# A change to a kernel

A Trainium2 kernel in raw Bass. Each change is traced through the code before it is run; then its result is given, and at the end why.

## The inputs

From the reference program:

~~~python
kernel_name = 'mk_seq_preln_d1_jaxref_r4_6215c9'
~~~

The reference program's inputs, by name, type and shape:

~~~text
L0_attn_x: float32 [8, 1024, 256]
L0_attn_in_proj_w: float32 [1024, 256]
L0_attn_conv_w: float32 [512, 512, 4]
L0_attn_conv_b: float32 [512]
L0_attn_dt_w: float32 [512, 512]
L0_attn_dt_b: float32 [512]
L0_attn_A_log: float32 [512, 16]
L0_attn_D: float32 [512]
L0_attn_B_w: float32 [16, 512]
L0_attn_C_w: float32 [16, 512]
L0_attn_out_w: float32 [256, 512]
L0_ffn_gate_w: float32 [8, 256]
L0_ffn_w_gate: float32 [8, 256, 352]
L0_ffn_w_up: float32 [8, 256, 352]
L0_ffn_w_down: float32 [8, 352, 256]
L0_ffn_sw_gate: float32 [256, 352]
L0_ffn_sw_up: float32 [256, 352]
L0_ffn_sw_down: float32 [352, 256]
L0_ffn_shared_gate_w: float32 [1, 256]
~~~

## The kernel

This version passes the check below. Parts that the changes do not touch are left out, as marked.

~~~python
from contextlib import ExitStack
import concourse.bass as bass
from concourse import mybir
F32 = mybir.dt.float32
F32R = mybir.dt.float32r
I32 = mybir.dt.int32
U32 = mybir.dt.uint32
ALU = mybir.AluOpType
ACT = mybir.ActivationFunctionType
AX = mybir.AxisListType
BATCH, SEQ, DM = 8, 1024, 256
DI, NS, TAPS = 512, 16, 4
EXPERTS, HID = 8, 352
TOK = BATCH * SEQ
P = 128
TC = 256
CHUNKS = TOK // TC
PER_SEQ = SEQ // TC
NT = TC // P
KM = DM // P
# ... lines 21 to 25 left out
PICKS = 2
TILE = TC
CAP = TOK + TILE
TILES = TOK * PICKS // TILE + EXPERTS
XG_ROWS = EXPERTS * CAP + TILE
OUT_ROWS = TOK + TILE
HALO = TAPS - 1
NEAR = 4
PIECES = NS // NEAR
THRING = 2 * HB
VRING = 8
# ... lines 37 to 41 left out
ROW = DM + 4
ID_COL, W_COL = DM, DM + 1
LN_EPS, STATE_EPS, DT_MIN, DT_MAX, CLIP = 1e-5, 1e-6, 1e-4, 1.0, 5.0
CLIP_EXP = 0.006737946999085467
EVACS, PROJ_USES, POST_USES = 8, 10, 6
HEAD = 1
class Chunk:
    def __init__(self, pair, par):
        self.pair, self.par = pair, par
        self.index = pair * 2 + par
    def plus(self, n):
        k = self.par + n
        return Chunk(self.pair + k // 2, k % 2)
    def fixed(self):
        return isinstance(self.index, int)
def wait(eng, sem, value):
    if not isinstance(value, int) or value > 0:
        eng.wait_ge(sem, value)
# ... lines 60 to 63 left out
def build(nc, x, wx, wconv, wz, wdt, wbc, wout, conv_b, dt_b, d_skip, a_log, wgate, wgu, wd, out):
# ... lines 65 to 67 left out
    b_scratch = nc.dram_tensor("b_scratch", [2, NS, TC], F32, kind="Internal").ap()
    ctx = ExitStack()
    with ctx:
        def sb(name, shape, dt=F32):
            return ctx.enter_context(nc.sbuf_tensor(name, shape, dt))
        def sem(name):
            return ctx.enter_context(nc.semaphore(name))
        w_gu = sb("w_gu", [P, KM, 2 * HID])
        w_dn = sb("w_dn", [P, HB, DM])
        w_conv = [sb(f"w_conv{i}", [P, TAPS, KM, DI], F32R) for i in range(2)]
# ... lines 78 to 80 left out
        w_out = sb("w_out", [P, KD, DM])
# ... lines 82 to 95 left out
        eps_col = sb("eps_col", [P, 1])
        neg_half = sb("neg_half", [P, NT])
        iota_i = sb("iota_i", [P, EXPERTS], I32)
        iota_f = sb("iota_f", [P, EXPERTS])
        halo_zero = sb("halo_zero", [P, KM, HALO])
        mask = sb("mask", [P, 1])
        x_in = [sb(f"x_in{i}", [P, NT, DM]) for i in range(2)]
        p_st = sb("p_st", [P, NT, 6])
# ... lines 104 to 109 stand in the diff
        dtu = [sb(f"dtu{i}", [P, KD, TC]) for i in range(2)]
        zs = [sb(f"zs{i}", [P, NT, DI]) for i in range(2)]
        c_tok = [sb(f"c_tok{i}", [P, NT, NS]) for i in range(2)]
        acc = [sb(f"acc{i}", [P, NT, DI]) for i in range(2)]
        b_all = [sb(f"b_all{i}", [P, NEAR, TC]) for i in range(2)]
        room = sb("room", [P, VRING + RING + 2, KD, TC])
        v = [room[:, i, :, :] for i in range(VRING)]
        da = [room[:, VRING + i, :, :] for i in range(RING)]
        dt = [room[:, VRING + RING + i, :, :] for i in range(2)]
        aid = [sb(f"aid{i}", [P, DI]) for i in range(2)]
        carry = sb("carry", [P, NS, KD])
        yT = sb("yT", [P, KD, TC])
        x_res = sb("x_res", [P, NT, DM])
        x1 = [sb(f"x1_{i}", [P, NT, DM]) for i in range(2)]
        o_st = sb("o_st", [P, NT, 6])
# ... lines 125 to 130 stand in the diff
        top = sb("top", [P, NT, 8])
        top_i = sb("top_i", [P, NT, 8], U32)
        top_f = sb("top_f", [P, NT, 2])
        r_in = sb("r_in", [P, 2, NT])
        r_exp = sb("r_exp", [P, 2, NT])
        r_den = sb("r_den", [P, 2, NT])
        r_w = sb("r_w", [P, 2, NT])
        w_sh = [sb(f"w_sh{i}", [P, NT]) for i in range(2)]
        w_second = [sb(f"w_second{i}", [P, NT]) for i in range(2)]
        hot = sb("hot", [P, PICKS, NT, EXPERTS])
        sel = sb("sel", [P, NT, EXPERTS])
        row_of = sb("row_of", [P, NT, EXPERTS])
        picked = sb("picked", [P, PICKS, NT, EXPERTS])
        dest_f = sb("dest_f", [P, PICKS * NT])
        dest = [sb(f"dest{i}", [P, PICKS * NT], U32) for i in range(2)]
# ... lines 146 to 160 left out
        parts = [("t_gu", KM, 2 * HID), ("t_dn", HB, DM), ("xt", NT, ROW), ("xtT", KM, TILE), ("yt", NT, DM)]
        assert max(2 * sum(k * n for _, k, n in parts), KD * (TAPS * DI + DM) + KM * DI) <= (VRING + RING + 2) * KD * TC
# ... lines 163 to 170 left out
        raw_z = late[:, KD * (TAPS * DI + DM):KD * (TAPS * DI + DM) + KM * DI].rearrange("p (k i) -> p k i", k=KM)
        raw_conv = late[:, 0:KD * TAPS * DI].rearrange("p (m t j) -> p m t j", m=KD, t=TAPS)
        raw_x = late[:, KD * TAPS * DI:KD * (TAPS * DI + DM)].rearrange("p (m i) -> p m i", m=KD)
        ids = [sb(f"ids{i}", [P, NT], U32) for i in range(2)]
        wts = [sb(f"wts{i}", [P, NT]) for i in range(2)]
        hid = sb("hid", [P, THRING, TC])
        up = sb("up", [P, 2, TC])
# ... lines 178 to 192 left out
        x_loaded = [sem(f"x_loaded{i}") for i in range(2)]
        res_loaded = sem("res_loaded")
        b_written = sem("b_written")
        b_loaded = [sem(f"b_loaded{i}") for i in range(2)]
        mask_done = sem("mask_done")
        norm_step = sem("norm_step")
        p_var_ready = sem("p_var_ready")
        p_rstd_ready = sem("p_rstd_ready")
# ... lines 201 to 207 stand in the diff
        zt_ready = sem("zt_ready")
        zs_done = sem("zs_done")
        dt_ready = sem("dt_ready")
        dtu_ready = sem("dtu_ready")
        da_ready = sem("da_ready")
        v_mul = sem("v_mul")
        v_ready = sem("v_ready")
# ... lines 215 to 226 left out
        o_var_ready = sem("o_var_ready")
        o_rstd_ready = sem("o_rstd_ready")
        xn2_ready = sem("xn2_ready")
# ... lines 230 to 233 left out
        scat_done = [sem(f"scat_done{i}") for i in range(2)]
# ... lines 235 to 255 left out
        NORM_STEPS = 2 * NT
        POST_STEPS = 1 + 2 * NT + (2 * NT + 1 + PICKS * NT) + 5 + (NT + 2) + 1
# ... lines 258 to 267 left out
        def run(body):
            body.start()
            c0 = Chunk(0, 0)
            body(c0, None, c0.plus(1), c0.plus(2))
            with body.eng.Fori(0, (CHUNKS - 4) // 2) as i:
                for c in (Chunk(i, 1), Chunk(i, 1).plus(1)):
                    body(c, c.plus(-1), c.plus(1), c.plus(2))
            for n in range(CHUNKS - 3, CHUNKS + 1):
                c = Chunk(n // 2, n % 2)
# ... lines 277 to 279 left out
            for par in range(2):
                body.tile(Chunk(0, par), False)
            with body.eng.Fori(1, TILES // 2 - 1) as i:
                for par in range(2):
                    body.tile(Chunk(i, par), False)
            for par in range(2):
                body.tile(Chunk(TILES // 2 - 1, par), par == 1)
        def counted(t):
            return Chunk(t.pair + CHUNKS // 2, t.par)
# ... lines 289 to 293 left out
        def _(sp):
            def sp_wait(sem_, value):
                wait(sp, sem_, value)
                sp.sem_inc(sp_settled, 1)
            def load_x(c):
                sp_wait(pr_ready, c.plus(-2).index * PROJ_USES + 1)
                sp.dma_start(x_in[c.par][:, :, :], x_v[c.index, :, :, :]).then_inc(x_loaded[c.par], 16)
# ... lines 301 to 308 left out
            def load_b(c, p):
                sp_wait(b_written, c.index * 16 + 16)
                sp_wait(v_mul, c.index * NS + NEAR * (p - 1))
                src = b_scratch[c.par, NEAR * p:NEAR * (p + 1), :].rearrange("n t -> (n t)") \
                    .partition_broadcast(P)
                sp.dma_start(b_all[p % 2][:, :, :].rearrange("p n t -> p (n t)"), src) \
                  .then_inc(b_loaded[p % 2], 16)
            def store(c):
                sp_wait(mix_done, c.index + 1 + HEAD)
                sp.dma_start(out_v[c.index, :, :, :], x1[c.par][:, :, :]).then_inc(x1_stored[c.par], 16)
            class Body(Phases):
                eng = sp
                def start(self):
                    for i in range(2):
                        sp.sem_inc(x1_stored[i], 16)
                    load_x(Chunk(0, 0))
                    load_x(Chunk(0, 1))
# ... lines 326 to 338 left out
                    write_b(Chunk(0, 0))
                    load_b(Chunk(0, 0), 0)
                    load_b(Chunk(0, 0), 1)
                def __call__(self, scan, post, proj, norm):
                    if norm:
                        load_x(norm)
# ... lines 345 to 354 left out
                def before_tiles(self):
# ... lines 356 to 360 left out
                    for i in range(2):
                        sp.wait_ge(scat_done[i], CHUNKS // 2 * PICKS * NT * 16 + 16)
                    self.load_tokens(Chunk(0, 0))
# ... lines 364 to 384 left out
        def _(pe):
# ... lines 386 to 390 left out
            def proj_norm(c):
                pe.wait_ge(xn_ready, c.index * NT + NT)
                wait(pe, evac, c.index * EVACS - 1)
                transposes(pr_bank[0], [x_in[c.par][:, k, b * P:(b + 1) * P] for b in range(KM) for k in range(NT)]) \
                    .then_inc(pr_ready, 1)
            def proj_conv(c, half, j):
                pe.wait_ge(evac, c.index * EVACS + 1)
                col = (2 * half + j) * P
                for x_part, w_part in PASSES:
                    if x_part:
                        pe.wait_ge(xn_low, c.index + 1)
                    for n, (t, b) in enumerate((t, b) for t in range(TAPS) for b in range(KM)):
                        last = mm(pr_bank[1 - half][:, j * TC:(j + 1) * TC], w_conv[w_part][:, t, b, col:col + P],
                                  xnT[x_part][:, b, t:t + TC], start=(n == 0 and (x_part, w_part) == PASSES[0]),
                                  stop=(n == TAPS * KM - 1 and (x_part, w_part) == PASSES[-1]))
                if j == 1:
                    last.then_inc(pr_ready, 1)
            def proj_dt(c, half):
                pe.wait_ge(evac, c.index * EVACS + 3)
                for j in range(2):
                    col = (2 * half + j) * P
                    for b in range(KD):
                        last = mm(pr_bank[1 - half][:, j * TC:(j + 1) * TC], w_dt[:, b, col:col + P],
                                  uT[:, b, :], start=(b == 0), stop=(b == KD - 1))
                last.then_inc(pr_ready, 1)
            def proj_bc(c):
                pe.wait_ge(evac, c.index * EVACS + 4)
                for b in range(KD):
                    mm(pr_bank[1][0:NS, 0:TC], w_bc[:, b, 0:NS], uT[:, b, :], start=(b == 0), stop=(b == KD - 1))
                for k in range(NT):
                    for b in range(KD):
                        last = mm(pr_bank[1][:, TC + k * NS:TC + (k + 1) * NS], uT[:, b, k * P:(k + 1) * P],
                                  w_bc[:, b, NS:2 * NS], start=(b == 0), stop=(b == KD - 1))
                last.then_inc(pr_ready, 1)
            def proj_z(c, k):
                pe.wait_ge(evac, c.index * EVACS + 5 + k)
                for n, (b, (x_part, w_part)) in enumerate((b, q) for b in range(KM) for q in PASSES):
                    last = mm(pr_bank[k][:, :], xnT[x_part][:, b, HALO + k * P:HALO + (k + 1) * P],
# ... lines 429 to 436 left out
            def state_transpose(c, n):
                pe.wait_ge(half_ready, halves(c, n + 1))
                for k in range(NT):
                    wait(pe, taken[k], c.index * NS + n)
                    transposes(tr_bank[k], [v[n % VRING][:, b, k * P:(k + 1) * P] for b in range(KD)]) \
                        .then_inc(tr_ready, 1)
            def post_y(c, h):
                pe.wait_ge(y_ready, c.index + 1)
                wait(pe, o_free, c.index * POST_USES + h + HEAD)
# ... lines 446 to 449 left out
            def post_out(c):
                pe.wait_ge(o_free, c.index * POST_USES + 2 + HEAD)
                for k in range(NT):
                    for b in range(KD):
                        last = mm(o_bank[:, k * DM:(k + 1) * DM], yT[:, b, k * P:(k + 1) * P], w_out[:, b, :],
                                  start=(b == 0), stop=(b == KD - 1))
                last.then_inc(o_ready, 1)
            def post_norm(c):
                pe.wait_ge(xn2_ready, c.index * NT + NT)
                pe.wait_ge(o_free, c.index * POST_USES + 3 + HEAD)
                transposes(o_bank, [xn2[c.par][:, k, b * P:(b + 1) * P] for b in range(KM) for k in range(NT)]) \
# ... lines 461 to 475 left out
            def gate_up(c, u, w, xT, tiled):
# ... lines 477 to 483 left out
                for g in range(2):
                    col = g * HID + u * P
                    for b in range(KM):
                        last = mm(bank[0:rows, g * TC:(g + 1) * TC], w[:, b, col:col + rows], xT[:, b, :],
                                  start=(b == 0), stop=(b == KM - 1))
                last.then_inc(gu_ready, 1)
            def down(c, w, tiled):
                pe.wait_ge(h_ready, c.index * UNITS + HB + 1 + HEAD)
                pe.wait_ge(mix_done, c.index + HEAD)
                for k in range(NT):
                    for m in range(HB):
                        rows = HROWS[m]
                        last = mm(dn_bank(tiled)[:, k * DM:(k + 1) * DM],
# ... lines 497 to 499 left out
            def tile_transpose(t):
                pe.wait_ge(xt_loaded[t.par], t.pair * 16 + 16)
# ... lines 502 to 515 left out
            class Body(Phases):
                eng = pe
                def start(self):
                    pe.sem_inc(dn_ready, 1 + HEAD)
                    pe.wait_ge(w_raw, 16 * RAW_LOADS)
                    for t in range(TAPS):
# ... lines 522 to 526 left out
                    pe.wait_ge(comp_done, TAPS * KM + 1)
                    pe.wait_ge(low_done, TAPS * KM + 1)
# ... lines 529 to 531 left out
                    proj_norm(Chunk(0, 0))
                    for slot in range(NS):
                        project(Chunk(0, 0), slot)
                    proj_norm(Chunk(0, 1))
                def __call__(self, scan, post, proj, norm):
                    for slot in range(NS):
# ... lines 538 to 553 left out
                        if norm and slot == NS - 1:
                            proj_norm(norm)
# ... lines 556 to 560 left out
                def before_tiles(self):
                    tile_transpose(Chunk(0, 0))
                def tile(self, t, last):
                    c = counted(t)
                    pe.wait_ge(o_free, CHUNKS * POST_USES + t.index + 1 + HEAD)
                    pe.wait_ge(gu_loaded[t.par], t.pair * 16 + 16)
# ... lines 567 to 570 left out
                    if not (t.fixed() and t.index == 0):
# ... lines 572 to 575 left out
                def tile_down(self, t):
                    pe.wait_ge(dn_loaded[t.par], t.pair * 16 + 16)
# ... lines 578 to 580 left out
        def _(act):
            af = nc.scalar.activation
            def decays(c, n):
                if n == 0:
                    act.wait_ge(dt_ready, c.index + 1)
                wait(act, half_ready, halves(c, n - RING + 1))
                for b in range(KD):
                    last = af(da[n % RING][:, b, :], dt[c.par][:, b, :], ACT.Exp, scale=neg_a[:, b, n:n + 1])
                last.then_inc(da_ready, 1)
            def add_eps(c, n, h):
                act.wait_ge(v_mul, c.index * NS + n + 1)
                wait(act, half_ready, bank_free(c, n, h))
                af(v_slot(n, h)[:, :], v[n % VRING][:, 2 * h:2 * h + 2, :].rearrange("p b t -> p (b t)"), ACT.Identity,
                   bias=eps_col[:, 0:1]).then_inc(v_ready, 1)
            def keep_last(c, n):
                act.wait_ge(half_ready, halves(c, n + 1))
                src = v[n % VRING][:, :, TC - 1]
                if c.par:
                    if n == 0:
                        act.wait_ge(mask_done, c.pair + 1)
                    af(carry[:, n, :], src, ACT.Copy, scale=mask[:, 0:1]).then_inc(carry_done, 1)
                else:
                    af(carry[:, n, :], src, ACT.Copy).then_inc(carry_done, 1)
            def aid_product(c, n):
                i = n - AIDED[0]
                act.wait_ge(tr_ready, c.index * NS * NT + NT * n + NT)
                wait(act, aid_added, c.index * len(AIDED) + i - 1)
                af(aid[i % 2][:, :], tr_bank[1][:, :], ACT.Copy, scale=c_tok[c.par][:, 1, n:n + 1]) \
# ... lines 609 to 626 stand in the diff
                done = c.index * PROJ_USES
                if slot in (2, 4):
                    h = slot // 2 - 1
                    act.wait_ge(pr_ready, done + 2 + h)
                    for j in range(2):
                        b = 2 * h + j
                        last = af(uT[:, b, :], pr_bank[1 - h][:, j * TC:(j + 1) * TC], ACT.Identity,
                                  bias=vec[:, 0, b:b + 1])
                    last.then_inc(evac, 1)
                if slot == 7:
                    for h in range(2):
                        act.wait_ge(pr_ready, done + 4 + h)
                        for j in range(2):
                            b = 2 * h + j
                            last = af(dt[c.par][:, b, :], pr_bank[1 - h][:, j * TC:(j + 1) * TC], ACT.Sigmoid,
                                      bias=vec[:, 1, b:b + 1])
                        last.then_inc(evac, 1)
                if slot == 8:
                    act.wait_ge(pr_ready, done + 6)
                    wait(act, b_written, c.index * 16)
                    af(b_row[:, :], pr_bank[1][0:NS, 0:TC], ACT.Copy).then_inc(b_ready, 1)
                    af(c_tok[c.par][:, :, :], pr_bank[1][:, TC:TC + NT * NS].rearrange("p (k n) -> p k n", k=NT),
                       ACT.Copy).then_inc(evac, 1)
                if slot in (9, 10):
                    k = slot - 9
                    act.wait_ge(pr_ready, done + 7 + k)
                    wait(act, y_ready, c.index - 1)
                    af(zs[c.par][:, k, :], pr_bank[k][:, :], ACT.Tanh, scale=0.5).then_inc(zt_ready, 1)
                if slot in (14, 15):
                    k = slot - 14
                    act.wait_ge(pr_ready, done + 9 + k)
                    af(acc[c.par][:, k, :], pr_bank[k][:, :], ACT.Copy).then_inc(evac, 1)
            def finish(c, slot):
                if slot in (1, 2):
                    h = slot - 1
# ... lines 662 to 667 stand in the diff
                if slot == 9:
                    act.wait_ge(r_in_ready, c.index * 2 + 2)
                    af(r_exp[:, :, :], r_in[:, :, :], ACT.Exp).then_inc(r_exp_ready, 1)
            def gate(c, u, tiled):
                rows = HROWS[u]
                bank = gu_bank(c, u, tiled)
                act.wait_ge(gu_ready, c.index * UNITS + u + 1)
                act.wait_ge(dn_ready, c.index + HEAD)
                af(hid[0:rows, hid_slot(c, u), :], bank[0:rows, 0:TC], ACT.Tanh, scale=0.5).then_inc(th_ready, 1)
                act.wait_ge(h_ready, c.index * UNITS + u + HEAD)
                af(up[0:rows, (c.par + u) % 2, :], bank[0:rows, TC:2 * TC], ACT.Copy).then_inc(up_ready, 1)
            class Body(Phases):
                eng = act
                def start(self):
                    act.sem_inc(up_ready, 1 + HEAD)
                    act.wait_ge(w_early, 16 * EARLY_LOADS)
                    af(a_exp[:, :, :], a_raw[:, :, :], ACT.Exp).then_inc(a_exp_done, 1)
                    for n in range(TAPS * KM):
                        act.wait_ge(comp_mm, n + 1)
                        af(w_conv[0][:, n // KM, n % KM, :], banks[n][:, :], ACT.Copy).then_inc(comp_done, 1)
# ... lines 688 to 693 stand in the diff
                    take_normed(Chunk(0, 1))
                    for n in range(DECAY_LEAD):
                        decays(Chunk(0, 0), n)
                    for n, h in ((0, 0), (0, 1), (1, 0)):
                        add_eps(Chunk(0, 0), n, h)
                def __call__(self, scan, post, proj, norm):
                    def ahead(n):
                        return (None, 0) if not scan else (scan, n) if n < NS else (proj, n - NS)
                    for slot in range(NS):
                        c, n = ahead(slot + 1)
                        if c:
                            add_eps(c, n, 1)
                        if scan and slot - 1 in AIDED:
                            aid_product(scan, slot - 1)
                        if post:
# ... lines 709 to 714 stand in the diff
                        c, n = ahead(slot + 2)
                        if c:
                            add_eps(c, n, 0)
                        if scan:
                            keep_last(scan, slot)
                        c, n = ahead(slot + DECAY_LEAD)
                        if c:
                            decays(c, n)
                        if norm and slot == NS - 1:
                            take_normed(norm)
                def before_tiles(self):
                    self.turned(Chunk(0, 0))
                def turned(self, t):
                    act.wait_ge(o_ready, CHUNKS * POST_USES + t.index + 1)
                    af(xtT[t.par], o_bank[:, :].rearrange("p (b t) -> p b t", b=KM), ACT.Copy).then_inc(o_free, 1)
                def tile(self, t, last):
# ... lines 731 to 735 left out
                    if not (t.fixed() and t.index == 0):
# ... lines 737 to 740 left out
                def tile_out(self, t):
                    act.wait_ge(dn_ready, counted(t).index + 2 + HEAD)
                    if not (t.fixed() and t.pair == 0):
                        act.wait_ge(sent[t.par], t.pair * NT * 16)
                    act.wait_ge(ids_ready, t.index + 1)
                    for k in range(NT):
                        last = af(yt[t.par][:, k, :], dn_bank(True)[:, k * DM:(k + 1) * DM], ACT.Copy,
                                  scale=wts[t.par][:, k:k + 1])
# ... lines 749 to 753 left out
        def _(pool):
            def b_times_dtu(c, n):
# ... lines 756 to 760 left out
                wait(pool, tr_ready, c.index * NS * NT + NT * (n - VRING + 1))
                wait(pool, carry_done, c.index * NS + n - VRING + 1)
                row = b_all[piece % 2][:, n % NEAR:n % NEAR + 1, :].to_broadcast([P, KD, TC])
                nc.gpsimd.tensor_tensor(out=v[n % VRING][:, :, :], in0=dtu[c.par][:, :, :], in1=row, op=ALU.mult) \
                    .then_inc(v_mul, 1)
            def aid_sum(c, n):
                i = n - AIDED[0]
                pool.wait_ge(aid_ready, c.index * len(AIDED) + i + 1)
                pool.wait_ge(taken[1], c.index * NS + n)
# ... lines 770 to 778 stand in the diff
                pool.sem_inc(pool_settled, 1)
                for k in range(NT):
                    m = n * NT + k
                    nc.gpsimd.indirect_dma_start(
                        out=xg[:, :], out_offset=bass.IndirectOffsetOnAxis(ap=dest[c.par][:, m:m + 1], axis=0),
                        in_=xn2[c.par][:, k, :], in_offset=None).then_inc(scat_done[c.par], 16)
            def hidden(c, u):
# ... lines 786 to 789 left out
                nc.gpsimd.tensor_tensor(out=block_, in0=block_, in1=up[0:rows, (c.par + u) % 2, :], op=ALU.mult) \
                    .then_inc(h_ready, 1)
            class Body(Phases):
                eng = pool
                def start(self):
# ... lines 795 to 800 left out
                    nc.gpsimd.memset(halo_zero[:, :, :], 0.0).then_inc(pool_const, 1)
                    nc.gpsimd.memset(mask[:, :], 0.0).then_inc(pool_const, 1)
                    nc.gpsimd.memset(zeros[:, :, :], 0.0).then_inc(pool_const, 1)
                    nc.gpsimd.memset(xn2[0][:, :, DM:ROW], 0.0)
                    nc.gpsimd.memset(xn2[1][:, :, DM:ROW], 0.0)
# ... lines 806 to 814 left out
                    nc.gpsimd.iota(iota_i[:, :], pattern=[[1, EXPERTS]], base=0, channel_multiplier=0) \
                        .then_inc(pool_const, 1)
                    nc.gpsimd.memset(neg_half[:, :], -0.5).then_inc(pool_const, 1)
                    pool.wait_ge(pool_const, 11)
                    for i in range(2):
                        pool.dma_start(xg[EXPERTS * CAP + i * P:EXPERTS * CAP + (i + 1) * P, :], zeros[:, i, :]) \
                            .then_inc(scat_done[i], 16)
# ... lines 822 to 828 stand in the diff
                    for n in range(MUL_LEAD):
                        b_times_dtu(Chunk(0, 0), n)
                def __call__(self, scan, post, proj, norm):
                    for slot in range(NS):
                        n = slot + MUL_LEAD
                        if scan and n < NS:
                            b_times_dtu(scan, n)
                        if scan and proj and n >= NS:
                            b_times_dtu(proj, n - NS)
# ... lines 838 to 846 stand in the diff
                        if post and slot == 11:
                            scatter(post, 0)
                        if post and slot == 15:
                            scatter(post, 1)
                def before_tiles(self):
                    for i in range(2):
                        pool.wait_ge(x1_stored[i], 16 * (CHUNKS // 2) + 16)
                    pool.wait_ge(dump_zero, 16 * NT)
                def tile(self, t, last):
                    hidden(counted(t), 0)
                    hidden(counted(t), 1)
                    if not (t.fixed() and t.index == 0):
# ... lines 859 to 862 left out
                def send(self, t):
                    pool.wait_ge(yt_ready, t.index + 1)
                    pool.wait_ge(ids_ready, t.index + 1)
                    if not (t.fixed() and t.index == 0):
                        last = t.plus(-1)
                        pool.wait_ge(sent[last.par], (last.pair + 1) * NT * 16)
# ... lines 869 to 876 left out
        def _(dve):
            vec_e = nc.vector
            def settle():
                dve.sem_inc(settled, 1)
            class Steps:
                def __init__(self, sem_, per, c):
                    self.sem, self.per, self.c, self.k = sem_, per, c, 0
                def did(self, ins):
                    self.k += 1
# ... lines 886 to 892 stand in the diff
                settle()
# ... lines 894 to 922 stand in the diff
                                    in1=xnT[0][:, :, HALO:HALO + TC], op=ALU.subtract).then_inc(xn_low, 1)
            def proj_dt(c):
                dve.wait_ge(evac, c.index * EVACS + 5)
                d = dt[c.par][:, :, :]
                vec_e.tensor_scalar(out=d, in0=d, scalar1=DT_MIN, scalar2=DT_MAX, op0=ALU.max, op1=ALU.min) \
                    .then_inc(dt_ready, 1)
                dve.wait_ge(dt_ready, c.index + 1)
                vec_e.tensor_tensor(out=dtu[c.par][:, :, :], in0=d, in1=uT[:, :, :], op=ALU.mult) \
                    .then_inc(dtu_ready, 1)
            def proj_gate(c, k):
                dve.wait_ge(zt_ready, c.index * NT + k + 1)
                g = zs[c.par][:, k, :]
                vec_e.scalar_tensor_tensor(out=g, in0=g, scalar=1.0, in1=pr_bank[k][:, :], op0=ALU.add,
                                           op1=ALU.mult).then_inc(zs_done, 1)
            def scans(c, n, flag):
# ... lines 938 to 943 left out
                wait(dve, carry_done, c.plus(-1).index * NS + n + 1)
                for h in range(2):
                    dve.wait_ge(v_ready, halves(c, n) + h + 1)
                    for j in range(2):
                        b = 2 * h + j
                        init = 0.0 if c.fixed() and c.index == 0 else carry[:, n, b:b + 1]
                        s = v[n % VRING][:, b, :]
                        last = vec_e.tensor_tensor_scan(s, da[n % RING][:, b, :], v_slot(n, h)[:, j * TC:(j + 1) * TC],
                                                        init, ALU.mult, ALU.add)
                    last.then_inc(half_ready, 1)
            def c_times_state(c, n):
                for k in range(NT):
# ... lines 956 to 965 left out
                    vec_e.scalar_tensor_tensor(out=a, in0=tr_bank[k][:, :], scalar=c_tok[c.par][:, k, n:n + 1],
                                               in1=a, op0=ALU.mult, op1=ALU.add).then_inc(taken[k], 1)
            def post_gate(c):
# ... lines 969 to 972 left out
                vec_e.scalar_tensor_tensor(out=a, in0=a, scalar=0.5, in1=zs[c.par][:, :, :], op0=ALU.mult,
                                           op1=ALU.mult).then_inc(y_ready, 1)
            def finish(c, slot, step):
                if slot == 0:
                    post_gate(c)
                if slot == 4:
                    dve.wait_ge(o_ready, c.index * POST_USES + 3)
                    dve.wait_ge(res_loaded, c.index * 16 + 16)
                    dve.wait_ge(x1_stored[c.par], c.pair * 16 + 16)
                    r = x1[c.par][:, :, :].rearrange("p k d -> p (k d)")
                    step.did(vec_e.tensor_tensor(out=r, in0=o_bank[:, :], in1=x_res[:, :, :]
                                                 .rearrange("p k d -> p (k d)"), op=ALU.add))
# ... lines 985 to 995 stand in the diff
                        .then_inc(o_free, 1)
                    dve.wait_ge(o_free, c.index * POST_USES + 5 + HEAD)
                    settle()
                    for k in range(NT):
                        step.did(vec_e.max(top[:, k, :], lg[:, k, 0:EXPERTS]))
                    step.sync()
                    vec_e.tensor_tensor(out=r_in[:, 0, :], in0=top[:, :, 1], in1=top[:, :, 0], op=ALU.subtract) \
                        .then_inc(r_in_ready, 1)
                    vec_e.tensor_scalar_mul(r_in[:, 1, :], lg[:, :, EXPERTS], -1.0).then_inc(r_in_ready, 1)
                    for k in range(NT):
                        step.did(vec_e.max_index(top_i[:, k, :], top[:, k, :], lg[:, k, 0:EXPERTS]))
                    step.sync()
                    step.did(vec_e.tensor_copy(top_f[:, :, :], top_i[:, :, 0:2]))
                    step.sync()
                    for k in range(NT):
                        for n in range(PICKS):
                            step.did(vec_e.tensor_scalar(out=hot[:, n, k, :], in0=iota_f[:, :],
                                                         scalar1=top_f[:, k, n:n + 1], scalar2=None,
                                                         op0=ALU.is_equal))
                    step.sync()
                    vec_e.tensor_tensor(out=sel[:, :, :], in0=hot[:, 0, :, :], in1=hot[:, 1, :, :], op=ALU.add) \
                        .then_inc(sel_ready, 1)
                if slot == 10:
                    dve.wait_ge(r_exp_ready, c.index + 1)
                    step.did(vec_e.tensor_scalar_add(r_den[:, :, :], r_exp[:, :, :], 1.0))
                    step.sync()
                    step.did(vec_e.reciprocal(r_w[:, :, :], r_den[:, :, :]))
                    step.sync()
                    step.did(vec_e.tensor_scalar_mul(r_w[:, :, :], r_w[:, :, :], 0.5))
                    step.sync()
                    step.did(vec_e.tensor_copy(w_sh[c.par][:, :], r_w[:, 1, :]))
                    vec_e.tensor_copy(xn2[c.par][:, :, W_COL], r_w[:, 0, :])
                    step.did(vec_e.tensor_tensor(out=w_second[c.par][:, :], in0=r_exp[:, 0, :],
                                                 in1=r_w[:, 0, :], op=ALU.mult))
                if slot == 10:
                    dve.wait_ge(o_ready, c.index * POST_USES + 6)
                    for k in range(NT):
                        last = vec_e.tensor_tensor(out=row_of[:, k, :], in0=o_bank[:, k * EXPERTS:(k + 1) * EXPERTS],
                                                   in1=base[:, :], op=ALU.add)
                        step.did(last)
                    step.sync()
                    vec_e.tensor_tensor(out=base[:, :], in0=o_bank[:, NT * EXPERTS:(NT + 1) * EXPERTS],
                                        in1=base[:, :], op=ALU.add).then_inc(o_free, 1)
                    for n in range(PICKS):
                        last = vec_e.tensor_tensor(out=picked[:, n, :, :], in0=hot[:, n, :, :], in1=row_of[:, :, :],
                                                   op=ALU.mult)
                    step.did(last)
                    step.sync()
                    step.did(vec_e.tensor_reduce(dest_f[:, :], picked[:, :, :, :]
                                                 .rearrange("p n k e -> p (n k) e"), AX.X, ALU.add))
                    step.sync()
                    vec_e.tensor_copy(xn2[c.par][:, :, ID_COL].bitcast(U32), token_f[:, :])
                    vec_e.tensor_copy(dest[c.par][:, :], dest_f[:, :]).then_inc(dest_ready, 1)
                if slot == 15:
                    dve.wait_ge(scat_done[c.par], c.pair * PICKS * NT * 16 + 16 + NT * 16)
                    vec_e.tensor_copy(xn2[c.par][:, :, W_COL], w_second[c.par][:, :]).then_inc(dest_ready, 1)
                    step.did(vec_e.tensor_scalar_add(token_f[:, :], token_f[:, :], float(TC)))
                    assert step.k == POST_STEPS, step.k
            def gated(c, u, tiled):
# ... lines 1055 to 1058 left out
                vec_e.scalar_tensor_tensor(out=h, in0=h, scalar=1.0, in1=gu_bank(c, u, tiled)[0:rows, 0:TC],
                                           op0=ALU.add, op1=ALU.mult).then_inc(hg_ready, 1)
            def mix(c):
                dve.wait_ge(dn_ready, c.index + 2 + HEAD)
                for k in range(NT):
                    r = x1[c.par][:, k, :]
                    last = vec_e.scalar_tensor_tensor(out=r, in0=dn_bank(False)[:, k * DM:(k + 1) * DM],
                                                      scalar=w_sh[c.par][:, k:k + 1], in1=r, op0=ALU.mult,
                                                      op1=ALU.add)
                last.then_inc(mix_done, 1)
            def tile_table():
                done = [0]
                def did(ins):
                    done[0] += 1
                    ins.then_inc(table_step, 1)
                    dve.wait_ge(table_step, done[0])
                full = [P, TILES, EXPERTS]
                did(vec_e.tensor_copy(tab_zero[:, :], base[:, :]))
                did(vec_e.tensor_tensor(out=n_tok[:, :], in0=base[:, :], in1=first_row[:, :], op=ALU.subtract))
# ... lines 1078 to 1082 left out
                did(vec_e.tensor_tensor_scan(n_incl[:, :], ones[:, 0:EXPERTS], n_tiles[:, :], 0.0, ALU.mult, ALU.add))
# ... lines 1084 to 1086 left out
                did(vec_e.tensor_tensor(out=past_t[:, :, :], in0=past[:, :, :],
                                        in1=n_tiles[:, :].unsqueeze(1).to_broadcast(full), op=ALU.mult))
                did(vec_e.tensor_reduce(t_used[:, :], past_t[:, :, :], AX.X, ALU.add))
                did(vec_e.tensor_tensor(out=t_row[:, :], in0=step_f[:, :], in1=t_used[:, :], op=ALU.subtract))
# ... lines 1091 to 1096 left out
            class Body(Phases):
                eng = dve
                def start(self):
# ... lines 1100 to 1104 left out
                    for b in range(KD):
                        last = vec_e.tensor_scalar(out=diag_d[:, b, :], in0=ident[:, :], scalar1=vec[:, 2, b:b + 1],
                                                   scalar2=None, op0=ALU.mult)
                    last.then_inc(dve_const, 1)
                    vec_e.tensor_copy(step_f[:, :], step_i[:, :])
                    vec_e.tensor_copy(token_f[:, :], token_i[:, :])
                    vec_e.tensor_copy(iota_f[:, :], iota_i[:, :]).then_inc(dve_const, 1)
                    dve.wait_ge(dve_const, 2)
                    vec_e.tensor_scalar_mul(first_row[:, :], iota_f[:, :], float(CAP))
                    vec_e.tensor_scalar_mul(base[:, :], iota_f[:, :], float(CAP))
                    dve.wait_ge(a_exp_done, 1)
                    vec_e.tensor_scalar_mul(neg_a[:, :, :], a_exp[:, :, :], -1.0).then_inc(dve_const, 1)
                    vec_e.reduce_max(a_max[:, 0:1], a_exp[:, :, :].rearrange("p b n -> p (b n)"), AX.X) \
# ... lines 1118 to 1124 stand in the diff
                                            in1=w_conv[0][:, n // KM, n % KM, :], op=ALU.subtract) \
                            .then_inc(low_done, 1)
                    dve.wait_ge(comp_done, TAPS * KM + 1)
                    vec_e.tensor_tensor(out=w_z[1][:, :, :], in0=raw_z, in1=w_z[0][:, :, :], op=ALU.subtract) \
                        .then_inc(low_done, 1)
                    low_normed(Chunk(0, 0))
                    dve.wait_ge(a_max_done, 1)
                    vec_e.tensor_scalar(out=a_flag[:, :], in0=a_max[:, 1:2], scalar1=CLIP, scalar2=None,
                                        op0=ALU.is_gt).then_inc(dve_const, 1)
                    dve.wait_ge(dve_const, 5)
                    self.flag = dve.value_load(a_flag[0:1, 0:1], min_val=0, max_val=1)
                    proj_dt(Chunk(0, 0))
                    proj_gate(Chunk(0, 0), 0)
                    proj_gate(Chunk(0, 0), 1)
                def __call__(self, scan, post, proj, norm):
                    step = Steps(post_step, POST_STEPS, post) if post else None
                    for slot in range(NS):
                        if slot == 2 and scan and not scan.par:
                            wait(dve, carry_done, scan.index * NS)
                            vec_e.tensor_scalar(out=mask[:, :], in0=mask[:, :], scalar1=-1.0, scalar2=1.0,
                                                op0=ALU.mult, op1=ALU.add).then_inc(mask_done, 1)
# ... lines 1146 to 1150 left out
                            c_times_state(post, NS - 1)
                        if slot > 0 and scan:
                            c_times_state(scan, slot - 1)
                        if post:
                            finish(post, slot, step)
                        if proj and slot == 8:
                            proj_dt(proj)
                        if proj and slot in (12, 13):
# ... lines 1159 to 1166 stand in the diff
                            if slot == MIX_SLOT:
                                mix(post)
                def before_tiles(self):
                    tile_table()
                def tile(self, t, last):
                    dve.wait_ge(xt_loaded[t.par], t.pair * 16 + 16)
                    if not (t.fixed() and t.pair == 0):
                        dve.wait_ge(sent[t.par], t.pair * NT * 16)
# ... lines 1175 to 1180 left out
def kernel(**inputs):
# ... lines 1182 to 1195 left out
    dn = np.concatenate([dn, np.zeros((FFNS, HB * P - HID, DM), dn.dtype)], axis=1)
    arrays = {
        "x": cont(g["L0_attn_x"].reshape(TOK, DM)),
        "wx": rows(in_w[0:DI]),
        "wconv": cont(g["L0_attn_conv_w"].transpose(1, 2, 0).reshape(KD, P, TAPS, DI).transpose(1, 0, 2, 3)),
# ... lines 1201 to 1210 left out
        "wd": cont(dn.reshape(FFNS, HB, P, DM).transpose(0, 2, 1, 3)),
# ... lines 1212 to 1215 left out
    out = nc.dram_tensor("out_0", (OUT_ROWS, DM), F32, kind="ExternalOutput").ap()
    build(nc, *args, out)
    r = run_bass_kernel_spmd(nc, [{f"in_{k}": a for k, a in arrays.items()}], core_ids=[0])
    return r.results[0]["out_0"][:TOK].reshape(BATCH, SEQ, DM)
~~~

## The check

Each version is built for the chip and then run in the instruction-level simulator with its race detector on. The run must end, and the outputs must be finite and agree with the reference within bounds. A version can fail by a data race, a semaphore race, a deadlock, NaN or inf, wrong values, a read of memory that it has not written, or a refusal by the build. The simulator fills memory that was never written with NaN and refuses most reads of bytes that still belong to an earlier tile. The race detector takes semaphore waits and drains, with what follows from them, as order. Queue order serves between TensorE's matmuls and transposes, except in the row-tile case below; on another engine it does not order a compute instruction's write after an earlier compute instruction's read, whatever the distance. It also counts as data races, when nothing orders them, two engines on one PSUM bank and 32-partition quadrant, reads included; two matmuls from different row tiles of one tiling mode into one bank and quadrant; and two Pool instructions in which different Q7 cores both read or both write the same 16 partitions, the cores being counted from each operand's start partition. A wait on an engine's compute instruction covers its earlier compute instructions. Most reads of SBUF or PSUM bytes last written under another tensor's name are refused, padding included.

## Change 1, to the kernel above

~~~diff
--- before.py
+++ after.py
@@ -104,6 +104,8 @@
         p_mv = sb("p_mv", [P, NT, 2])
         p_var = sb("p_var", [P, NT])
         p_rstd = sb("p_rstd", [P, NT])
+        p_neg = sb("p_neg", [P, NT])
+        p_shift = sb("p_shift", [P, NT])
         xnT = [sb(f"xnT{i}", [P, KM, HALO + TC], F32R) for i in range(2)]
         uT = sb("uT", [P, KD, TC])
         b_row = sb("b_row", [NS, TC])
@@ -125,6 +127,8 @@
         o_mv = sb("o_mv", [P, NT, 2])
         o_var = sb("o_var", [P, NT])
         o_rstd = sb("o_rstd", [P, NT])
+        o_neg = sb("o_neg", [P, NT])
+        o_shift = sb("o_shift", [P, NT])
         xn2 = [sb(f"xn2_{i}", [P, NT, ROW]) for i in range(2)]
         xn2T = sb("xn2T", [P, KM, TC])
         lg = sb("lg", [P, NT, FFNS])
@@ -201,7 +205,6 @@
         xn_ready = sem("xn_ready")
         pr_ready = sem("pr_ready")
         halo_done = sem("halo_done")
-        halo_low = sem("halo_low")
         xn_low = sem("xn_low")
         evac = sem("evac")
         b_ready = sem("b_ready")
@@ -609,18 +612,29 @@
                     .then_inc(taken[1], 1)
                 act.wait_ge(taken[1], c.index * NS + n + 1)
                 act.sem_inc(aid_ready, 1)
+            def normed(dst, src, scale, shift, ready):
+                for k in range(NT):
+                    af(dst[:, k, 0:DM], src[:, k, :], ACT.Identity, scale=scale[:, k:k + 1],
+                       bias=shift[:, k:k + 1]).then_inc(ready, 1)
+            def norm_apply(c):
+                act.wait_ge(p_rstd_ready, c.index * 2 + 2)
+                normed(x_in[c.par], x_in[c.par], p_rstd, p_shift, xn_ready)
             def take_normed(c):
                 act.wait_ge(pr_ready, c.index * PROJ_USES + 1)
                 if c.fixed() and c.index == 0:
-                    af(xnT[0][:, :, 0:HALO], halo_zero[:, :, :], ACT.Copy)
+                    for part in xnT:
+                        af(part[:, :, 0:HALO], halo_zero[:, :, :], ACT.Copy)
                 else:
-                    tail = xnT[0][:, :, TC:TC + HALO]
+                    act.wait_ge(xn_low, c.index)
                     if c.par == 0:
                         act.wait_ge(mask_done, c.pair)
-                        af(xnT[0][:, :, 0:HALO], tail, ACT.Copy, scale=mask[:, 0:1]).then_inc(halo_done, 1)
-                    else:
-                        af(xnT[0][:, :, 0:HALO], tail, ACT.Copy).then_inc(halo_done, 1)
-                    act.wait_ge(halo_done, c.index)
+                    for part in xnT:
+                        tail = part[:, :, TC:TC + HALO]
+                        if c.par == 0:
+                            af(part[:, :, 0:HALO], tail, ACT.Copy, scale=mask[:, 0:1]).then_inc(halo_done, 1)
+                        else:
+                            af(part[:, :, 0:HALO], tail, ACT.Copy).then_inc(halo_done, 1)
+                    act.wait_ge(halo_done, c.index * 2)
                 af(xnT[0][:, :, HALO:HALO + TC], pr_bank[0][:, :].rearrange("p (b t) -> p b t", b=KM), ACT.Copy) \
                     .then_inc(evac, 1)
             def project(c, slot):
@@ -662,6 +676,10 @@
                     act.wait_ge(o_ready, c.index * POST_USES + h + 1)
                     af(yT[:, 2 * h:2 * h + 2, :], o_bank[:, :].rearrange("p (b t) -> p b t", b=2), ACT.Copy) \
                         .then_inc(o_free, 1)
+                if slot == 5:
+                    act.wait_ge(o_rstd_ready, c.index * 2 + 2)
+                    act.wait_ge(scat_done[c.par], c.pair * PICKS * NT * 16 + 16)
+                    normed(xn2[c.par], x1[c.par], o_rstd, o_shift, xn2_ready)
                 if slot == 6:
                     act.wait_ge(o_ready, c.index * POST_USES + 4)
                     af(xn2T[:, :, :], o_bank[:, :].rearrange("p (b t) -> p b t", b=KM), ACT.Copy).then_inc(o_free, 1)
@@ -688,6 +706,8 @@
                     af(w_z[0][:, :, :], raw_z, ACT.Copy).then_inc(comp_done, 1)
                     act.wait_ge(pool_const, 11)
                     act.wait_ge(dve_const, 3)
+                    for n in range(2):
+                        norm_apply(Chunk(0, n))
                     take_normed(Chunk(0, 0))
                     for slot in range(NS):
                         project(Chunk(0, 0), slot)
@@ -709,6 +729,8 @@
                             finish(post, slot)
                         if proj:
                             project(proj, slot)
+                        if norm and slot == 4:
+                            norm_apply(norm)
                         if post:
                             for u in units_of(slot):
                                 gate(post, u, False)
@@ -770,9 +792,12 @@
                 wait(pool, aid_added, c.index * len(AIDED) + i)
                 a = acc[c.par][:, 1, :]
                 nc.gpsimd.tensor_tensor(out=a, in0=a, in1=aid[i % 2][:, :], op=ALU.add).then_inc(aid_added, 1)
-            def rstd(out, var, ready, done, c):
+            def rstd(out, var, neg, shift, ready, done, c):
                 pool.wait_ge(ready, c.index + 1)
                 nc.gpsimd.tensor_tensor(out=out[:, :], in0=var[:, :], in1=neg_half[:, :], op=ALU.pow) \
+                    .then_inc(done, 1)
+                pool.wait_ge(done, c.index * 2 + 1)
+                nc.gpsimd.tensor_tensor(out=shift[:, :], in0=neg[:, :], in1=out[:, :], op=ALU.mult) \
                     .then_inc(done, 1)
             def scatter(c, n):
                 pool.wait_ge(dest_ready, c.index * 2 + n + 1)
@@ -822,7 +847,7 @@
                         pool.dma_start(out[TOK + i * P:TOK + (i + 1) * P, :], zeros[:, 0, 0:DM]) \
                             .then_inc(dump_zero, 16)
                     for n in range(2):
-                        rstd(p_rstd, p_var, p_var_ready, p_rstd_ready, Chunk(0, n))
+                        rstd(p_rstd, p_var, p_neg, p_shift, p_var_ready, p_rstd_ready, Chunk(0, n))
                     pool.wait_ge(dve_const, 4)
                     nc.gpsimd.partition_all_reduce(a_max[:, 1:2], a_max[:, 0:1], P, bass.bass_isa.ReduceOp.max) \
                         .then_inc(a_max_done, 1)
@@ -838,9 +863,9 @@
                         if scan and slot - 1 in AIDED:
                             aid_sum(scan, slot - 1)
                         if post and slot == 4:
-                            rstd(o_rstd, o_var, o_var_ready, o_rstd_ready, post)
+                            rstd(o_rstd, o_var, o_neg, o_shift, o_var_ready, o_rstd_ready, post)
                         if norm and slot == 2:
-                            rstd(p_rstd, p_var, p_var_ready, p_rstd_ready, norm)
+                            rstd(p_rstd, p_var, p_neg, p_shift, p_var_ready, p_rstd_ready, norm)
                         if post:
                             for u in units_of(slot):
                                 hidden(post, u)
@@ -886,7 +911,7 @@
                     ins.then_inc(self.sem, 1)
                 def sync(self):
                     dve.wait_ge(self.sem, self.c.index * self.per + self.k)
-            def stats(c, src, st, mv, var, step, ready):
+            def stats(c, src, st, mv, var, neg, step, ready):
                 for k in range(NT):
                     step.did(vec_e.bn_stats(st[:, k, :], src[:, k, :]))
                 step.sync()
@@ -894,29 +919,12 @@
                 for k in range(NT):
                     step.did(vec_e.bn_aggr(mv[:, k, :], st[:, k, :]))
                 step.sync()
+                vec_e.tensor_scalar_mul(neg[:, :], mv[:, :, 0], -1.0)
                 vec_e.tensor_scalar_add(var[:, :], mv[:, :, 1], LN_EPS).then_inc(ready, 1)
-            def normed(dst, src, mv, rstd, ready):
-                for k in range(NT):
-                    vec_e.tensor_scalar(out=dst[:, k, 0:DM], in0=src[:, k, :], scalar1=mv[:, k, 0:1],
-                                        scalar2=rstd[:, k:k + 1], op0=ALU.subtract, op1=ALU.mult).then_inc(ready, 1)
             def norm_stats(c):
                 dve.wait_ge(x_loaded[c.par], c.pair * 16 + 16)
-                stats(c, x_in[c.par], p_st, p_mv, p_var, Steps(norm_step, NORM_STEPS, c), p_var_ready)
-            def norm_apply(c):
-                dve.wait_ge(p_rstd_ready, c.index + 1)
-                normed(x_in[c.par], x_in[c.par], p_mv, p_rstd, xn_ready)
+                stats(c, x_in[c.par], p_st, p_mv, p_var, p_neg, Steps(norm_step, NORM_STEPS, c), p_var_ready)
             def low_normed(c):
-                if c.fixed() and c.index == 0:
-                    vec_e.tensor_copy(xnT[1][:, :, 0:HALO], halo_zero[:, :, :])
-                else:
-                    tail = xnT[1][:, :, TC:TC + HALO]
-                    if c.par == 0:
-                        dve.wait_ge(mask_done, c.pair)
-                        vec_e.tensor_scalar(out=xnT[1][:, :, 0:HALO], in0=tail, scalar1=mask[:, 0:1], scalar2=None,
-                                            op0=ALU.mult).then_inc(halo_low, 1)
-                    else:
-                        vec_e.tensor_copy(xnT[1][:, :, 0:HALO], tail).then_inc(halo_low, 1)
-                    dve.wait_ge(halo_low, c.index)
                 dve.wait_ge(evac, c.index * EVACS + 1)
                 vec_e.tensor_tensor(out=xnT[1][:, :, HALO:HALO + TC],
                                     in0=pr_bank[0][:, :].rearrange("p (b t) -> p b t", b=KM),
@@ -985,11 +993,7 @@
                     step.sync()
                     dve.sem_inc(x1_ready, 1)
                     dve.sem_inc(o_free, 1)
-                    stats(c, x1[c.par], o_st, o_mv, o_var, step, o_var_ready)
-                if slot == 5:
-                    dve.wait_ge(o_rstd_ready, c.index + 1)
-                    dve.wait_ge(scat_done[c.par], c.pair * PICKS * NT * 16 + 16)
-                    normed(xn2[c.par], x1[c.par], o_mv, o_rstd, xn2_ready)
+                    stats(c, x1[c.par], o_st, o_mv, o_var, o_neg, step, o_var_ready)
                 if slot == 8:
                     dve.wait_ge(o_ready, c.index * POST_USES + 5)
                     vec_e.tensor_copy(lg[:, :, :], o_bank[:, 0:NT * FFNS].rearrange("p (k e) -> p k e", k=NT)) \
@@ -1118,7 +1122,6 @@
                         .then_inc(dve_const, 1)
                     for n in range(2):
                         norm_stats(Chunk(0, n))
-                        norm_apply(Chunk(0, n))
                     for n in range(TAPS * KM):
                         dve.wait_ge(comp_done, n + 1)
                         vec_e.tensor_tensor(out=w_conv[1][:, n // KM, n % KM, :], in0=banks[n][:, :],
@@ -1159,8 +1162,6 @@
                             proj_gate(proj, slot - 12)
                         if norm and slot == 2:
                             norm_stats(norm)
-                        if norm and slot == 3:
-                            norm_apply(norm)
                         if post:
                             for u in units_of(slot):
                                 gated(post, u, False)
~~~

### Trace

1. Hunks in order.
 - Tiles p_neg, p_shift, o_neg, o_shift, [P, 2] F32 each.
 - Semaphore halo_low is removed.
 - ACT: new `normed` and `norm_apply`; `take_normed` writes the halos of xnT[0] and xnT[1], with halo_done at two per chunk.
 - ACT `finish` slot 5 writes xn2 from x1, o_rstd, o_shift.
 - ACT start: `norm_apply` for chunks 0 and 1. ACT `__call__`: `norm_apply(norm)` at slot 4.
 - Pool `rstd`: takes neg and shift, adds a multiply, and increments done twice per chunk. Three call sites change.
 - DVE `stats` writes neg. DVE `normed`, `norm_apply`, the halo part of `low_normed`, slot 5 and the calls in start and at slot 3 are removed.

2. Operands. ACT Identity takes `scale=scale[:, k:k + 1]` and `bias=shift[:, k:k + 1]`, both [128,1] SBUF. The Trainium skill (ScalarE: Activation LUTs) allows per-partition pointer operands for both. The arithmetic is x*rstd + (-mean*rstd), which equals (x-mean)*rstd up to rounding. The Pool multiply has SBUF operands only. The four tiles add 32 data bytes per partition, so a space sum is skipped.

3. Pool counts. For chunk 0, pow raises p_rstd_ready to 1, `pool.wait_ge(done, c.index * 2 + 1)` asks for 1, and the multiply gives 2. ACT waits for `c.index * 2 + 2` = 2. Chunk 1 gives 3, 4, with waits 3 and 4. A middle chunk 10 gives 21, 22. The last chunk 31 gives 63, 64. The counts agree, and Pool's read of its own p_rstd is fenced.

4. First writers. `vec_e.tensor_scalar_mul(neg[:, :], mv[:, :, 0], -1.0)` follows `step.sync()`, so mv is complete. neg is issued before var, and var carries `.then_inc(ready, 1)`; a wait on an engine's compute instruction covers its earlier compute instructions. Pool therefore sees neg written.

5. Removed waits. The old DVE `norm_apply` held `dve.wait_ge(p_rstd_ready, c.index + 1)`. That wait also told DVE that Pool had finished reading p_var. The old start ran norm_stats(0), norm_apply(0), norm_stats(1), norm_apply(1). The new start runs norm_stats(0), norm_stats(1) with nothing between. Does anything else order the second write of p_var and p_neg after Pool's reads for chunk 0?
 - norm_stats(1) waits for `x_loaded[c.par]`, which is x_loaded[1] >= 16. SP's `load_x(Chunk(0, 1))` waits for pr_ready with index -1, a negative value, so `wait` emits nothing useful and the load needs no Pool work on p_var.
 - `stats` then waits twice on norm_step. Chunk 0 brings it to 2 and 4; chunk 1 waits for 6 and 8. Only DVE instructions raise it.
 - Then the `tensor_scalar_mul` on p_neg and the `tensor_scalar_add` on p_var are issued.
 No wait there is met by Pool's pow or multiply. The waits ahead of the pair in DVE's start precede p_var_ready = 1, and Pool reads only after that value, so they cannot cover these reads either.

6. The Pool side for chunk 0: `pool.wait_ge(ready, c.index + 1)` needs 1, pow reads p_var, a wait for p_rstd_ready 1 follows, then the multiply reads p_neg. The order DVE var(0) -> Pool pow(0) exists. The reverse order, pow(0) -> DVE var(1), does not. Pool may be late: before these calls it issues memsets, waits for pool_const 11 and starts DMAs. DVE can overwrite both tiles with chunk 1's statistics first. This is a write after a read across engines with no semaphore, so it is a data race on p_var and on p_neg.

7. The next link is p_rstd and p_shift. Pool runs rstd(0) then rstd(1). rstd(1) waits for p_var_ready >= 2, now raised by DVE without regard to ACT. ACT's norm_apply(0) reads p_rstd and p_shift after p_rstd_ready >= 2. ACT gets there only after the loop over comp_mm, the w_z copy, `act.wait_ge(pool_const, 11)` and `act.wait_ge(dve_const, 3)`. Pool's pow(1) overwrites p_rstd with no wait on xn_ready or any ACT increment after those reads. Formerly DVE read p_rstd for chunk 0 before its own var(1) increment, which closed this case. It is a second race, and a late ACT would use chunk 1's scale for chunk 0.

8. Halos. take_normed(0) fills both halves from halo_zero after pool_const 11. For chunk 1, `act.wait_ge(xn_low, c.index)` = 1 means DVE has written xnT[1] for chunk 0. Two increments bring halo_done to 2, and the wait asks for `c.index * 2` = 2; chunk 2 gives 4 and chunk 31 gives 62. The tail of each part is read before its overwrite: ACT waits on halo_done before writing xnT[0], and DVE writes xnT[1] after `dve.wait_ge(evac, c.index * EVACS + 1)`, an increment from the later ACT copy. PE's earlier reads of both halos precede the transpose that raises pr_ready to c*10+1, so these accesses close.

9. Start cycle? PE waits for comp_done 9 and low_done 9, then for xn_ready 2. ACT supplies comp_done before norm_apply. DVE supplies low_done after norm_stats, which needs only x. low_normed(0) waits for evac 1, from ACT take_normed(0), which needs PE proj_norm(0). take_normed(1) needs xn_low 1, from low_normed(0). This chain makes progress, so no deadlock shows.

10. Steady state. In slot 4 of ACT, norm_apply(norm) needs DVE's slot 2 and Pool's slot 2. DVE's scan waits on v_ready in later slots depend on ACT instructions after slot 4, so the next chunk's statistics come after those reads in the loop. The start has no such later wait between its two chunks.

11. xn2 path. ACT slot 5 waits for o_rstd_ready index*2+2 and for `scat_done[c.par]` at pair*64+16, so earlier scatters have finished reading xn2. x1 was written before o_var_ready. mix rewrites x1 only after dn_ready, downstream of xn2_ready through PE. W_COL and ID_COL lie outside `0:DM`. This closes.

12. Weighing. The order that the removed DVE wait gave is needed where norm_stats runs twice in start. The missing order between Pool's reads of p_var/p_neg and DVE's second write is present on every schedule and comes at the very start. The p_rstd/p_shift race has the same root. Wrong values may follow, but the unordered accesses come first. The forecast is a data race.

Verdict before the run: it fails with a data race (chance of passing: 3 in 100).

### Result

The version failed with a data race.

~~~text
RaceCondition: Single-core race (core 0)
WRITE(p_neg) without proper synchronization with prior op READ(p_neg) which is Pool instruction #26, but this WRITE is only synchronized with Pool instructions through #20.
Prior Instruction I-6148 :  PL TensorTensor wait:S[p_rstd_ready]>=1 out=[dt.float32@p_shift_set:[[2, 128], [1, 2]]] in=[dt.float32@p_neg_set:[[2, 128], [1, 2]], dt.float32@p_rstd_set:[[2, 128], [1, 2]]] op=AluOpType.mult  update:S[p_rstd_ready]++1
Current Instruction I-7106 : DVE TensorScalarPtr wait:S[norm_step]>=8 out=[dt.float32@p_neg_set:[[2, 128], [1, 2]]] in=[dt.float32@p_mv_set:[[4, 128], [2, 2]], -1] op0=AluOpType.mult reverse0=False op1=AluOpType.bypass reverse1=False apply_transpose=False is_tensor_scalar_addr=False is_scalar_tensor_tensor=False is_tensor_tensor_scan=False negate_second_output=False 
~~~

## Trying a fix

Steps 5 and 6 found it: DVE's chunk 1 write of `p_neg`, I-7106, is ordered only through Pool #20, not after multiply I-6148, #26. Step 7's `p_rstd`/`p_shift` race shares the gap; one `xn_ready` wait in DVE's start must close both.

~~~diff
--- before.py
+++ after.py
@@ -1122,4 +1122,5 @@
                         .then_inc(dve_const, 1)
                     for n in range(2):
+                        wait(dve, xn_ready, n * NT)
                         norm_stats(Chunk(0, n))
                     for n in range(TAPS * KM):
~~~

`xn_ready` reaches 2 after both chunk 0 reads on ACT, themselves behind Pool's multiply through `p_rstd_ready` >= 2. DVE's second statistics, and Pool's second pow behind them, then follow all those reads. The new risk is a cycle: ACT must reach `norm_apply` without `low_done`. Its printed waits need `comp_mm`, `pool_const` and `dve_const` 3, all likely reached earlier; eight products fit eight banks. A hidden fault in the loop remains possible. Chance of passing: 87 in 100.

The patched version passed the check.

The pass confirms that one wait closes both races at start-up and makes no cycle; the patched version was not run on a chip. This is a cure: each read precedes its overwrite. It gives up an overlap: ACT reaches `norm_apply` only after all of its `w_conv` copies and the `w_z` copy, so DVE's `low_done` subtractions now start behind them. Of the waits called likely, `comp_mm` and some `pool_const` increments rest on left-out lines; `dve_const` 3 is printed. ACT's start also waits on `w_early`, which the try did not list and whose increments are on left-out lines too.

## Why change 1 failed

The deciding rule, that a write after a read on another engine needs a wait between them, is the checker's. Before the change, DVE's own `norm_apply` supplied it: its wait on `p_rstd_ready` put Pool's read of `p_var` before the next statistics. The Trainium skill's architecture overview calls unsynchronised access by independent engines a real hazard, so a late Pool on a chip could use chunk 1's mean for chunk 0 (not run).

The trace in hindsight. The forecast was right. Steps 5 and 6 decided it: DVE's waits on `norm_step` for 6 and 8, and no wait on a Pool increment between the two chunks.

Step 7's second fault was named by no message. In the patched version it is closed as well, since DVE waits for `xn_ready` 2 before it raises `p_var_ready` to 2. The pass supports steps 8 and 11, whose lines it keeps. Step 10 rested partly on left-out lines, those that place the scans in DVE's slots.

To carry over. When work that one engine did in place moves to another, list what each deleted wait ordered. Then check every tile whose bytes are written again, at start-up as well as in the loop, for a wait or a chain of waits that puts the reads on other engines before the next write.
